# A change to a kernel

A Trainium2 kernel in raw Bass for eight cores. Each change is traced through the code before it is run; then its result is given, and at the end why.

## The inputs

From the reference program:

~~~python
kernel_name = 'mk_decoder_preln_d2_seqx_r8_5ab0f9'
~~~

The reference program's inputs, by name, type and shape, before any split over the cores:

~~~text
x: float32 [2, 256, 512]
ctx_4096: float32 [2, 512, 512]
L0_attn_Wq: float32 [512, 512]
L0_attn_bq: float32 [512]
L0_attn_Wk: float32 [256, 512]
L0_attn_bk: float32 [256]
L0_attn_Wv: float32 [256, 512]
L0_attn_bv: float32 [256]
L0_xattn_x1_scale: float32 [1]
L0_xattn_x1_zp: float32 [1]
L0_xattn_x2_scale: float32 [1]
L0_xattn_x2_zp: float32 [1]
L0_ffn_W: float32 [512, 512]
L0_ffn_b: float32 [512]
L1_attn_w_qkv: float32 [1536, 512]
L1_attn_b_qkv: float32 [1536]
L1_attn_w_out: float32 [512, 512]
L1_attn_b_out: float32 [512]
L1_xattn_Wq: float32 [512, 4096]
L1_xattn_Wk: float32 [512, 1024]
L1_xattn_Wv: float32 [512, 1024]
L1_xattn_Wo: float32 [4096, 512]
L1_xattn_q_norm_w: float32 [128]
L1_xattn_k_norm_w: float32 [128]
L1_ffn_base_W: float32 [512, 512]
L1_ffn_base_b: float32 [512]
L1_ffn_router_W: float32 [15, 512]
L1_ffn_router_b: float32 [15]
L1_ffn_A: float32 [8, 16, 512]
L1_ffn_B: float32 [8, 512, 16]
L1_ffn_expert_map: int32 [15]
~~~

## The kernel

This version passes the check below. Parts that the changes do not touch are left out, as marked.

~~~python
from contextlib import ExitStack
import numpy as np
import concourse.bass as bass
from concourse import mybir
F32 = mybir.dt.float32
BF16 = mybir.dt.bfloat16
I32 = mybir.dt.int32
ALU = mybir.AluOpType
ACT = mybir.ActivationFunctionType
AX = mybir.AxisListType
CORES = 8
P = 128
D = 512
# ... lines 14 to 20 left out
ROWS = SEQ // PER_BATCH
# ... lines 22 to 32 left out
KVH = 8
GQ = 4
# ... lines 35 to 40 left out
PIECE = 1024
PIECES = 10
STAGES = 4
KNS = 3
STEP = 256
EXT = 64
KHI, KLO, QLO, ALI, MAX, MSK = 0, HD, 2 * HD, 3 * HD, 3 * HD + 3, 3 * HD + 5
HALF = P // 2
VW = 32
def self_order(na, extras):
    order = []
    split_at = 0 if na > 1 else 1
    def parts(item):
        return [("part", item, c) for c in range(C)]
# ... lines 55 to 133 left out
A1_PADS = {("turn_q", 0): 2, ("max", 0, 0): 4, ("part", ("project", 2, 0), 0): 3, ("turn_q", 1): 1, ("max", 1, 0): 3}
# ... lines 135 to 148 left out
KVSEQ = [i for items in STRETCHES for i in items]
def decoder_program(nc, x, m0_scales, ctx_n, ctx_t, a0_w, a0_b, wkv, f0_w, f0_b, a1_w, a1_b, a1_wo, a1_bo,
                    x1_wq, x1_wo, x1_qn, x1_kn, f1_w, f1_b, f1_ar, f1_rb, f1_bt, f1_map, own, out):
# ... lines 152 to 154 left out
    def sem(name):
        return ctx.enter_context(nc.semaphore(name))
    with ctx:
# ... lines 158 to 173 left out
        lnrs = sb("lnrs", [P, T])
        lnve = sb("lnve", [P, T])
        neghalf = sb("neghalf", [P, 4])
        tabled = sb("tabled", [P, 1])
        fb = sb("fb", [P, D])
        boutb = sb("boutb", [P, D])
        colb = sb("colb", [P, D])
        HIGH = sb("HIGH", [P, PIECES * PIECE], BF16)
        LOW = sb("LOW", [P, PIECES * PIECE], BF16)
        CXTH, CXTL = (w[:, 0:2 * PIECE].rearrange("p (c n) -> p c n", c=C) for w in (HIGH, LOW))
        WH, WL = (w[:, 2 * PIECE:].rearrange("p (m c n) -> p m c n", m=2, c=C)[:, ::-1] for w in (HIGH, LOW))
        late = HIGH[:].bitcast(F32)
        F1T = late[:, 0:C * D].rearrange("p (c d) -> p c d", c=C)
        AR = late[:, C * D:C * D + C * (P + ROUTES)].rearrange("p (c d) -> p c d", c=C)
# ... lines 188 to 193 stand in the diff
                  for n in (0, 1))
        KTH, KTL = (kv[:, n * part:(n + 1) * part].bitcast(BF16).rearrange("p (h k) -> p h k", h=KVH) for n in (2, 3))
        W0 = kv[:, 0:2 * C * D].rearrange("p (s c m f) -> p s c m f", s=2, c=C, m=4)
        CXN = kv[:, 4096:4096 + CT * D]
        STG = kv[:, 6144:6144 + STAGES * PIECE].rearrange("p (s n) -> p s n", s=STAGES)
        FW = kv[:, 10240:10240 + C * D]
        room = sb("room", [P, ROOM])
        at = [0]
        def take(n):
            at[0] += n
            return room[:, at[0] - n:at[0]]
        W1 = take(G * C * 3 * P).rearrange("p (s c m f) -> p s c m f", s=G, c=C, m=3)
        WO = take(G * D).rearrange("p (g o) -> p g o", g=G)
        brow = take(G * 3 * P)
        nat_at = at[0]
        nat = take(2 * 4 * T * P)
        NAT = nat.rearrange("p (s m n) -> p s m n", s=2, m=4)
        KE = take(2 * T * HG * EXT // 2).bitcast(BF16).rearrange("p (s t e) -> p s t e", s=2, t=T)
        QE = take(2 * T * HG * EXT // 2).bitcast(BF16).rearrange("p (s t e) -> p s t e", s=2, t=T)
        KR = take(2 * 512).bitcast(BF16).rearrange("p (s n) -> p s n", s=2)
        QR = take(2 * 512).bitcast(BF16).rearrange("p (s n) -> p s n", s=2)
        VX = take(3 * T * HG * VW).rearrange("p (s a e) -> p s a e", s=3, e=VW)
        WID = 3 * P
        pe32 = take(RING * 2 * WID)
        PE32 = pe32.rearrange("p (r h k) -> p r h k", r=RING, h=2)
        quant = take(T * D)
        OTS = quant[:, 0:HG // 4 * T * P]
        SET = C * 3 * P
        W1P = [w.bitcast(BF16).rearrange("p (a n) -> p a n", a=2)
               for w in (take(SET), *(room[:, n * SET:(n + 1) * SET] for n in range(G - 1)))]
        att = take(G * T * P)
        ATT = att.rearrange("p (g n) -> p g n", g=G)
        CXQ = att.bitcast(BF16).rearrange("p (k d) -> p k d", k=CT)
        AT = take(T * P).rearrange("p (t f) -> p t f", t=T)
# ... lines 228 to 232 left out
        KN = nat[:, 0:KNS * D].rearrange("p (s d) -> p s d", s=KNS)
        SQJ = nat[:, KNS * D:KNS * D + 4 * P].rearrange("p (s d) -> p s d", s=4)
        used = at[0]
        at[0] = 0
        WQ = take(2 * C * D)
        WO1 = take(GQ * D)
        assert at[0] <= G * C * 3 * P
        at[0] = G * C * 3 * P
        wo_more = take(GQ * D)
        PX = take(2 * KEYS).rearrange("p (j k) -> p j k", j=2)
        assert at[0] <= nat_at
        at[0] = nat_at + 2 * 4 * T * P
        wq_more, wo_last = take(C * D), take(GQ * D)
        PXH, PXL = (take(2 * KEYS).bitcast(BF16).rearrange("p (s j k) -> p s j k", s=2, j=2) for _ in range(2))
# ... lines 247 to 259 stand in the diff
        posk = sb("posk", [P, T])
        albf = sb("albf", [P, 1, T * HG])
        albb = sb("albb", [P, 3, T * HG], BF16)
        qs = sb("qs", [P, 4])
        qsr = sb("qsr", [P, 2])
        qc = sb("qc", [P, 4])
        qa = sb("qa", [P, T])
        qb = sb("qb", [P, T])
        rowc = sb("rowc", [P, T])
        wab = sb("wab", [P, 1])
        wsc = sb("wsc", [P, 2])
        msq = sb("msq", [P, T])
        mab = sb("mab", [P, T])
        rrs = sb("rrs", [P, T])
        amx = sb("amx", [P, T])
# ... lines 275 to 292 left out
        HALVES = [(slice(i * ROWS, (i + 1) * ROWS), slice(i * D // 2, (i + 1) * D // 2)) for i in range(2)]
# ... lines 294 to 313 left out
        acc = ctx.enter_context(nc.psum_tensor("acc", [P, 1024], F32))
        OB = [acc[:, 0:512], acc[:, 512:1024]]
        RB = [TB[0][:], TB[1][:], OB[0], OB[1]]
# ... lines 317 to 328 left out
        m0_affine, m0_shift, m0_q, m0_turned, m0_xqt_a, m0_xqt_d, m0_rows, m0_prod, m0_y = (sem(f"m0_{n}") for n in (
            "affine", "shift", "quantised", "turned", "xqt_act", "xqt_dve", "rowsum", "product", "y"))
        f0_ms, f0_rms, f0_ready, f0_scaled, f0_q, f0_turned, f0_xqt_a, f0_xqt_d, f0_prod, f0_y, f0_gelu, f0_x = (
            sem(f"f0_{n}") for n in ("meansq", "rms", "scales", "scaled", "quantised", "turned", "xqt_act", "xqt_dve", "product", "y",
                                     "gelu", "added"))
        kv_proj, kv_nat, kv_ss, kv_eps, kv_r, kv_kn, kv_turned, kv_kth, kv_ktl, kv_vlow = (sem(f"kv_{n}") for n in (
            "proj", "natural", "squares", "plus_eps", "rms", "normed", "turned", "kt_high", "kt_low", "v_low"))
        cv_proj, cv_high, cv_low = (sem(f"ctx_v_{n}") for n in ("proj", "high", "low"))
        table_in = sem("table_loaded")
        xt_high, xt_low, own_mm, xts_ready, w1_high, w1_low = (sem(n) for n in (
            "xt_high", "xt_low", "own_rows", "xts_ready", "a1_w_high", "a1_w_low"))
        wq_in = [sem(f"wq_in{i}") for i in range(3)]
        wo_in = [sem(f"wo_in{i}") for i in range(3)]
        q_proj, q_nat, q_ss, q_eps, q_fac, q_turned, q_high, q_low = (sem(f"q_{n}") for n in (
            "proj", "natural", "squares", "plus_eps", "factor", "turned", "high", "low"))
# ... lines 344 to 349 stand in the diff
         g_out) = (sem(f"f1_{n}") for n in ("turned", "xt", "logits", "logits_max", "exps", "sel", "sel_turned",
                                            "selT", "w", "wexp", "h", "hT", "y", "oexp", "out"))
        class Steps:
            def __init__(self, eng, s):
                self.eng, self.s, self.n = eng, s, 0
            def __call__(self, ins):
                self.mark(ins)
                self.wait()
            def mark(self, ins):
                self.n += 1
                ins.then_inc(self.s, 1)
            def wait(self):
                self.eng.wait_ge(self.s, self.n)
        class Count:
            def __init__(self, s, base, n):
# ... lines 365 to 367 left out
        class SelfAttention:
            def __init__(self, n, na, extras, pads, before=None):
# ... lines 370 to 373 left out
                ends = {"b_in": 16, "proj": T * sets, "nat": T * sets, "high": 2 * sets + G, "low": sets + G,
                        "turned": sets + 2 * G, "out_act": G, "out_dve": sets + G, "scores": 7 * G, "max": 3 * G,
                        "msplit": G, "exps": 4 * G, "pv": 2 * G, "gathered": G, "o_turned": G, "o": G, "done": G,
# ... lines 377 to 381 left out
                (self.proj, self.nat, self.high, self.low, self.turned, self.out_act, self.out_dve, self.scores,
                 self.max, self.msplit, self.exps, self.pv, self.gathered, self.o_turned, self.o, self.done, self.att_turned,
                 self.att, self.y, self.b_in) = (self.counts[w] for w in (
                     "proj", "nat", "high", "low", "turned", "out_act", "out_dve", "scores", "max", "msplit",
                     "exps", "pv", "gathered", "o_turned", "o", "done", "att_turned", "att", "y", "b_in"))
                kinds = ("turn_k", "turn_q", "turn_m", "turn_o", "turn_att", "colsum", "weight_sum")
                filled = [i[1] if i[0] == "part" else i for i in self.order
                          if i[0] in kinds or (i[0] == "part" and i[2] == 0)]
                self.in_acc = {}
                for i, item in enumerate(self.order):
                    if item[0] == "part" and item[2] == 0:
                        at_ = [o for o in self.order[:i] if o[0] == "exp"][-1:]
                        if at_ and at_[0][2] == 2:
                            self.in_acc[item[1]] = at_[0][1]
# ... lines 396 to 398 left out
                self.highs = [i for i in self.order for _ in range(2 if i[0] == "keys" else 1)
# ... lines 400 to 404 left out
            def home(self, item):
                if item in self.in_acc:
                    return OB[(self.in_acc[item] + 1) % 2]
                return TB[self.bank(item)][:]
            def filled_ahead(self, g):
                return [i for i, at_ in self.in_acc.items() if at_ == g - 1]
# ... lines 411 to 420 left out
            def emptied(self, item):
# ... lines 422 to 429 left out
                if item[0] == "key":
                    return kv_nat, PROJ.index(("proj_k", item[1])) + 1
# ... lines 432 to 438 left out
        PROJ = [i for i in KVSEQ if i[0].startswith("proj")]
        at_inside = len([i for items in STRETCHES[:4] for i in items if i in PROJ])
        PROJ[at_inside:at_inside] = [("proj_k", n) for n in KEYS_INSIDE]
        PROJ_V = [i for i in PROJ if i[0] == "proj_v"]
# ... lines 443 to 446 left out
        def triangles(blocks, mask, n):
            for i in range(2):
                part = slice(i * HALF, (i + 1) * HALF)
                mm = nc.tensor.matmul(blocks[part, :, part], identb[part, part],
                                      mask[part, part].unsqueeze(1).to_broadcast([HALF, n, HALF]), start=False, stop=True)
            return mm
        def self_pe(pe, s):
            na = s.na
            def acc_free(item):
# ... lines 456 to 458 left out
                elif s is a1:
                    pe.wait_ge(*kv_emptied(kv_last(3, 4)))
            def ring_free(item):
# ... lines 462 to 464 left out
                elif s is a1:
# ... lines 466 to 474 left out
            spare = OB[1] if s is a0 else S[3]
            for item in s.order:
                kind = item[0]
                if s is a1 and item == ("max", 0, 1):
                    spare = OB[1]
# ... lines 480 to 482 left out
                if kind == "part":
                    _, filled, c = item
# ... lines 485 to 487 left out
                    if filled[0] == "project":
                        _, st, t = filled
                        nw = na + 2
                        if s is a0:
# ... lines 492 to 508 left out
                    if c == C - 1:
                        mm.then_inc({"project": s.proj.sem, "value": cv_proj, "key": kv_proj}[filled[0]], 1)
# ... lines 511 to 526 left out
                elif kind == "max":
                    _, g, r = item
# ... lines 529 to 537 left out
                    for i in range(n):
                        o = (i + (0 if r == 0 else 2 * (r - 1))) * 2 * P
                        for kt in range(w // P):
                            for half, bank in enumerate(banks):
                                rows = slice(half * EXT, (half + 1) * EXT)
# ... lines 543 to 549 left out
                elif kind == "exp":
                    _, g, r = item
# ... lines 552 to 558 left out
                    for n, (kt, qt) in enumerate(((0, 0), (0, 1), (1, 1))):
                        for hh, bank in enumerate(banks):
                            rows = slice(hh * EXT, (hh + 1) * EXT)
# ... lines 562 to 566 left out
                elif kind == "pv":
                    _, g, half = item
# ... lines 569 to 575 left out
                    if s is a1 and half == 0 and g < 2:
# ... lines 577 to 579 left out
                    for kt in range(T):
                        for j in range(4):
                            r, hh = 2 * half + j // 2, j % 2
                            o = kt * 2 * P
                            mm = nc.tensor.matmul(OB[g % 2][j * VW:(j + 1) * VW, cols + kt * P:cols + T * P],
# ... lines 585 to 588 left out
                elif kind == "turn_o":
# ... lines 590 to 597 left out
                    spare = OB[g % 2]
# ... lines 599 to 605 left out
                elif kind == "out":
                    _, g, t = item
# ... lines 608 to 625 left out
        def split_high(act, n):
            act.wait_ge(piece_in[n % STAGES], 16 * (n // STAGES + 1))
            nc.scalar.copy(HIGH[:, n * PIECE:(n + 1) * PIECE], STG[:, n % STAGES, :]).then_inc(piece_high, 1)
        def split_low(pool, n):
            pool.wait_ge(piece_high, n + 1)
            for o in range(0, PIECE, STEP):
                at_ = slice(n * PIECE + o, n * PIECE + o + STEP)
                sub = nc.gpsimd.tensor_tensor(LOW[:, at_], STG[:, n % STAGES, o:o + STEP], HIGH[:, at_], ALU.subtract)
            sub.then_inc(piece_low, 1)
        def load_table(function):
            nc.scalar.activation(tabled[:], neghalf[:, 0:1], function).then_inc(table_in, 1)
        def weights_high(act, n):
# ... lines 638 to 640 left out
            nc.scalar.copy(W1P[n][:, 0], W1[:, n].rearrange("p c m f -> p (c m f)")).then_inc(w1_high, 1)
        def weights_low(pool, n):
            pool.wait_ge(w1_high, n + 1)
            w = W1[:, n].rearrange("p c m f -> p (c m f)")
            for o in range(0, C * 3 * P, STEP):
                sub = nc.gpsimd.tensor_tensor(W1P[n][:, 1, o:o + STEP], w[:, o:o + STEP], W1P[n][:, 0, o:o + STEP],
                                              ALU.subtract)
            sub.then_inc(w1_low, 1)
        def self_act(act, s, scale):
            na = s.na
            for item in s.order:
                kind = item[0]
                if kind == "keys":
# ... lines 654 to 657 left out
                    nc.scalar.copy(rows_of(KE[:, st % 2], 0, 2),
# ... lines 659 to 662 left out
                    nc.scalar.copy(VX[:, st % 3, :, 0:HD], heads(NAT[:, st % 2, 1])).then_inc(s.high.sem, 1)
# ... lines 664 to 670 left out
                elif kind == "turn_q":
                    n = item[1]
                    act.wait_ge(*s.turned(s.turned_at(item)))
                    nc.scalar.copy(QR[:, n % 2, :], TBb[s.bank(item)]).then_inc(s.out_act.sem, 1)
                elif kind == "exp":
                    _, g, r = item
# ... lines 677 to 682 left out
                elif kind == "gather":
# ... lines 684 to 687 left out
                    nc.scalar.copy(OTS[:], OB[g % 2]).then_inc(s.gathered.sem, 1)
                elif kind == "turn_att":
                    g = item[1]
                    act.wait_ge(*s.att_turned(g + 1))
                    nc.scalar.copy(ATT[:, g, :], TB[s.bank(item)][:, 0:T * P]).then_inc(s.att.sem, 1)
# ... lines 693 to 708 left out
        def self_pool(pool, s):
            na = s.na
            for item in s.order:
# ... lines 712 to 717 left out
                elif item == ("quantise_ctx", 0):
                    pool.wait_ge(ctx_in, 16)
                    pool.wait_ge(qs_ready, 1)
                    for o in range(0, CT * D, 2 * STEP):
                        quantised = nc.gpsimd.tensor_scalar(CXN[:, o:o + 2 * STEP], CXN[:, o:o + 2 * STEP], qsr[:, 1:2],
                                                            qs[:, 3:4], ALU.mult, ALU.add)
                    quantised.then_inc(ctx_q, 1)
                elif item == ("quantise_w", 2):
# ... lines 726 to 728 left out
                    for o in range(0, C * D, 2 * STEP):
                        shifted = nc.gpsimd.tensor_scalar(quantised[:, o:o + 2 * STEP], FW[:, o:o + 2 * STEP], 1.0, -ROUND,
                                                          ALU.mult, ALU.add)
                    shifted.then_inc(w_q, 1)
                elif item == ("quantise_w", 0):
                    pool.wait_ge(small_evac, s.smalls.index(("weight_sum",)) + 1)
                    for o in range(0, C * D, 2 * STEP):
                        rounded = nc.gpsimd.tensor_scalar(FW[:, o:o + 2 * STEP], FW[:, o:o + 2 * STEP], wsc[:, 1:2], ROUND,
                                                          ALU.mult, ALU.add)
                    rounded.then_inc(w_q, 1)
        def self_dve(dve, s, scale, steps):
            na, nw = s.na, s.na + 2
            for item in s.order:
                kind = item[0]
                if kind == "project":
                    _, st, t = item
# ... lines 745 to 754 left out
                elif kind == "low_k":
                    st = item[1]
                    if s is a1:
# ... lines 758 to 761 left out
                    if s is a1:
                        steps.wait()
                    nc.vector.tensor_tensor(rows_of(KE[:, st % 2], KLO)[:, :, 0], heads(NAT[:, st % 2, 0]),
                                            rows_of(KE[:, st % 2], KHI)[:, :, 0], ALU.subtract).then_inc(s.low.sem, 1)
                elif kind == "low_q":
# ... lines 767 to 770 left out
                    nc.vector.scalar_tensor_tensor(out=rows_of(qe, QLO)[:, :, 0],
                                                   in0=heads(NAT[:, (g // na) % 2, s.queries_of(g)]), scalar=scale,
                                                   in1=rows_of(qe, 0)[:, :, 0], op0=ALU.mult, op1=ALU.subtract
# ... lines 774 to 779 left out
                elif kind == "max":
                    _, g, r = item
# ... lines 782 to 788 left out
                    if r == 2:
# ... lines 790 to 793 left out
                        nc.vector.tensor_tensor(rows[:, :, :, MAX + 1], nmax[:, g % 2], rows[:, :, :, MAX],
                                                ALU.subtract).then_inc(s.msplit.sem, 1)
                elif kind == "turn_o":
# ... lines 797 to 800 left out
                    if s is a1 and g > 0:
                        dve.wait_ge(*s.att_turned(g))
                    dst = AT if s is a1 else osc[:]
# ... lines 804 to 806 left out
                    if s is a0:
                        dve.wait_ge(*s.o(g + 1))
                        f0 = (g % na) * 2 * P + (g // na) * P
                        nc.vector.tensor_tensor(X[:, :, f0:f0 + P], X[:, :, f0:f0 + P], osc[:], ALU.add
                                                ).then_inc(s.done.sem, 1)
# ... lines 812 to 816 left out
                elif item == ("quantise_ctx", 2):
                    dve.wait_ge(ctx_q, 2)
                    nc.vector.tensor_scalar(CXQ[:].rearrange("p k d -> p (k d)"), CXN, ROUND + 255.0, ROUND + 128.0,
                                            ALU.min, ALU.subtract).then_inc(ctx_q, 1)
# ... lines 821 to 846 left out
        def project_chunk(bank, m, kt, half, c):
# ... lines 848 to 851 left out
            f = slice(half * 512, (half + 1) * 512)
# ... lines 853 to 857 left out
        def value_high(bank, kt, half):
            return nc.scalar.copy(VH[:, kt, half * 4:half * 4 + 4, :].rearrange("p h d -> p (h d)"), bank)
        def value_low(bank, kt, half):
            v = slice(half * 4, half * 4 + 4)
            return nc.vector.tensor_tensor(VL[:, kt, v, :].rearrange("p h d -> p (h d)"), bank,
                                           VH[:, kt, v, :].rearrange("p h d -> p (h d)"), ALU.subtract)
# ... lines 864 to 866 left out
        def kv_emptied(item):
            kind, n = item
            if kind == "proj_k":
                return kv_nat, PROJ.index(item) + 1
# ... lines 871 to 873 left out
        def kv_pe(pe, items):
            for item in items:
                kind, n = item
                at_ = KVSEQ.index(item)
                if at_ >= 4:
                    pe.wait_ge(*kv_emptied(KVSEQ[at_ - 4]))
# ... lines 880 to 885 left out
                else:
                    m, units = (0, KUNITS) if kind == "proj_k" else (1, VUNITS)
                    project_kv(kv_bank(item), m, *units[n]).then_inc(kv_proj, 1)
        def key_copy(act, item, bank=None):
            n = item[1]
            act.wait_ge(kv_proj, PROJ.index(item) + 1)
            if n >= KNS:
                act.wait_ge(kv_turned, n - KNS + 1)
            nc.scalar.copy(KN[:, n % KNS, :], bank if bank is not None else kv_bank(item)).then_inc(kv_nat, 1)
        def key_squares(act, n):
            act.wait_ge(kv_nat, PROJ.index(("proj_k", n)) + 1)
# ... lines 897 to 901 left out
        def kv_act(act, items):
            for item in items:
# ... lines 904 to 910 left out
                else:
# ... lines 912 to 914 left out
                    else:
                        act.wait_ge(kv_proj, PROJ.index(item) + 1)
                        value_high(kv_bank(item), *VUNITS[n]).then_inc(kv_nat, 1)
        def kv_dve(dve, items):
            for item in items:
                kind, n = item
                if kind == "turn_k":
                    kt, half = KUNITS[n]
                    h, k = slice(half * 4, half * 4 + 4), slice(kt * P, (kt + 1) * P)
                    dve.wait_ge(kv_kth, n + 1)
                    nc.vector.scalar_tensor_tensor(out=KTL[:, h, k], in0=kv_bank(item).rearrange("p (h k) -> p h k", h=4),
                                                   scalar=wqk[:, 0:1], in1=KTH[:, h, k], op0=ALU.mult, op1=ALU.subtract
                                                   ).then_inc(kv_ktl, 1)
                elif kind == "proj_v":
                    dve.wait_ge(kv_nat, PROJ.index(item) + 1)
# ... lines 930 to 941 left out
        def block_stats(dve, s, g):
            dve.wait_ge(*s.done(g + 1))
# ... lines 944 to 966 left out
        def ln_normalise():
            for t in range(T):
                nc.vector.tensor_scalar(XN[:, t, :], X[:, t, :], lnmv[:, t, 0:1], lnrs[:, t:t + 1], ALU.subtract,
# ... lines 970 to 980 left out
        def turned_parts_high(act, n):
            for t in range(T):
                act.wait_ge(ln_turned, T * TURNS[n] + t + 1)
                nc.scalar.copy(XTH[:, :, t * P:(t + 1) * P], turned(t)).then_inc(xt_high, 1)
        def turned_parts_low(dve, n):
            for t in range(T):
                dve.wait_ge(xt_high, T * (TURNS[n] - 1) + t + 1)
                nc.vector.tensor_tensor(XTL[:, :, t * P:(t + 1) * P], turned(t), XTH[:, :, t * P:(t + 1) * P], ALU.subtract
# ... lines 989 to 993 left out
            return (XRING.index(item) + 1) % 2
        def q_bank(h):
            return S[h] if h < 2 else TB[x_bank(("q", h))]
        def qt_bank(h):
            return S[2 + h] if h < 2 else TB[x_bank(("qt", h))]
        def kv_last(bank, stretches=len(STRETCHES)):
            return [i for items in STRETCHES[:stretches] for i in items if KVSEQ.index(i) % 4 == bank][-1]
        def pt_emptied(h, i):
            return (x_ptd, h + 1) if i in PT_DVE else (x_pta, 2 * h + PT_ACT.index(i) + 1)
        def x_emptied(item):
            if item[0] == "q":
                return q_nat, item[1] + 1
            if item[0] == "qt":
                return q_low, item[1] + 1
# ... lines 1008 to 1013 stand in the diff
            def piece(n):
                if n >= STAGES:
                    sp.wait_ge(piece_low, n - STAGES + 1)
                src = ctx_t[n] if n < 2 else wkv[n - 2]
                sp.dma_start(STG[:, n % STAGES, :], src).then_inc(piece_in[n % STAGES], 16)
            def late_loads():
                sp.wait_ge(kv_proj, len(PROJ))
                for dst, src in ((F1T, f1_w), (AR, f1_ar), (BT, f1_bt),
                                 *((f1bb[half], f1_b[cols].partition_broadcast(ROWS)) for half, cols in HALVES)):
                    sp.dma_start(dst, src).then_inc(late_in, 16)
            for t in range(T):
                sp.dma_start(X[:, t, :], x[:, t, :]).then_inc(x_in[t], 16)
            sp.dma_start(W0[:, 0, 0:C // 2], a0_w[0, :, 0:C // 2]).then_inc(a0.w_in[0], 16)
            sp.dma_start(W0[:, 0, C // 2:], a0_w[0, :, C // 2:]).then_inc(a0.w_rest, 16)
# ... lines 1028 to 1055 left out
            sp.dma_start(mapi[:], f1_map).then_inc(f1_small_in, 16)
            sp.wait_ge(*a1.proj(G * T))
            for h in range(2):
                sp.dma_start(WQs[h], x1_wq[h]).then_inc(wq_in[h], 16)
            sp.dma_start(WOs[0], x1_wo[0]).then_inc(wo_in[0], 16)
            sp.wait_ge(*a1.y(T))
            sp.dma_start(WOs[1], x1_wo[1]).then_inc(wo_in[1], 16)
            sp.dma_start(WQs[2], x1_wq[2]).then_inc(wq_in[2], 16)
            sp.dma_start(WOs[2], x1_wo[2]).then_inc(wo_in[2], 16)
            for h in range(3, 5):
                sp.wait_ge(q_proj, h - 2)
                sp.dma_start(WQs[h % 3], x1_wq[h]).then_inc(wq_in[h % 3], 16)
            for h in range(5, KVH + 3):
                if h < KVH:
                    sp.wait_ge(q_proj, h - 2)
# ... lines 1071 to 1079 stand in the diff
            sp.wait_ge(out_done, 32)
        @block.gpsimd
        def _(pool):
            nc.gpsimd.memset(onesb[:], 1.0).then_inc(warm, 1)
            nc.gpsimd.memset(ident[:], 0.0).then_inc(zeroed, 1)
            nc.gpsimd.memset(neghalf[:], -0.5).then_inc(half_set, 1)
            pool.wait_ge(zeroed, 1)
            nc.gpsimd.affine_select(out=ident[:], in_=ident[:], compare_op=ALU.not_equal, fill=1.0, base=0,
                                    pattern=[[-1, P]], channel_multiplier=1).then_inc(consts, 1)
            nc.gpsimd.memset(GEL[:, 0, 0:2 * P], 0.0).then_inc(zeroed, 1)
            pool.wait_ge(half_set, 1)
            ln_pool(pool, 0)
            pool.wait_ge(consts, 1)
            nc.gpsimd.tensor_copy(identb[:], ident[:]).then_inc(identb_done, 1)
            pool.wait_ge(zeroed, 2)
# ... lines 1095 to 1113 left out
            pool.wait_ge(ln_norm, T * NORMS[2] + T)
            for t in range(T):
                for cols in (slice(o, o + STEP) for o in range(0, D, STEP)):
                    add = nc.gpsimd.tensor_tensor(X[:, t, cols], X[:, t, cols], XN[:, t, cols], ALU.add)
            add.then_inc(rows_set, 1)
            kv_pool(pool, STRETCHES[1][2:])
            ln_pool(pool, 3)
            kv_pool(pool, STRETCHES[2])
            weights_low(pool, 1)
            pool.wait_ge(ln_norm, T * NORMS[3] + T)
            pool.wait_ge(bout_in, 32)
            for t in range(T):
                for cols in (slice(o, o + STEP) for o in range(0, D, STEP)):
                    add = nc.gpsimd.tensor_tensor(X[:, t, cols], X[:, t, cols], boutb[:, cols], ALU.add)
            add.then_inc(rows_set, 1)
# ... lines 1129 to 1139 stand in the diff
        def warm_up(n, bank=OB[0]):
            for _ in range(n):
                nc.tensor.matmul(bank.rearrange("p (n k) -> p n k", k=P), onesb[:],
                                 onesb[:].unsqueeze(1).to_broadcast([P, 512 // P, P]), start=True, stop=True)
        @block.tensor
        def _(pe):
            pe.wait_ge(warm, 1)
            warm_up(12)
            pe.wait_ge(consts, 1)
            ln_pe(pe, 0)
            warm_up(3)
            pe.wait_ge(identb_done, 3)
            pe.wait_ge(consts, 6)
            pe.wait_ge(xt_act, T)
            self_pe(pe, a0)
            warm_up(4, OB[1])
# ... lines 1156 to 1158 left out
            pe.wait_ge(*a0.done(G))
# ... lines 1160 to 1247 left out
                qh, ql = QTH[:, h % 2, j * P:(j + 1) * P], QTL[:, h % 2, j * P:(j + 1) * P]
                for k0, k1 in ((0, 512), (512, KEYS)):
                    mm = split_product(pair[j][:, k0:k1], qh, ql, KTH[:, h, k0:k1], KTL[:, h, k0:k1], True, True)
                mm.then_inc(x_sc, 1)
            def turn_probs(h, i):
                b = ring_free(("pt", h, i))
                if i == 0:
                    pe.wait_ge(x_lo, 2 * h + 2)
                for kk in range(2):
                    for a, src in enumerate((PXH, PXL)):
                        for j in range(2):
                            o = ((kk * 2 + a) * 2 + j) * P
                            mm = nc.tensor.transpose(TBb[b][:, o:o + P], src[:, h % 2, j, (2 * i + kk) * P:(2 * i + kk + 1) * P],
                                                     identb[:])
# ... lines 1262 to 1268 stand in the diff
                    pe.wait_ge(*kv_emptied(kv_last(2)))
                if h == 4 and i == 0:
                    pe.wait_ge(kv_vlow, len(PROJ_V))
                pe.wait_ge(*pt_emptied(h, i))
                for kk in range(2):
                    k, slot = 2 * i + kk, (3 * h + i) % 6
                    mm = split_product(OB[0][:, 0:2 * P], VH[:, k, h, :], VL[:, k, h, :], PXT[:, slot, kk, 0, :],
                                       PXT[:, slot, kk, 1, :], k == 0, k == KT_N - 1)
                if i == 2:
                    mm.then_inc(x_pv, 1)
# ... lines 1279 to 1292 stand in the diff
                for i, (_, cols) in enumerate(HALVES):
                    nc.tensor.matmul(own_sum(i), OWN[:, t, :], X[:, t, cols], start=(t == 0), stop=False)
            kv_pe(pe, STRETCHES[5][:2])
            for h in range(2):
                project_q(h)
            kv_pe(pe, STRETCHES[5][2:5])
            for h in range(2):
                turn_q(h)
            kv_pe(pe, STRETCHES[5][5:])
            for j in range(2):
                scores(0, j)
            kv_pe(pe, STRETCHES[6][:2])
            for j in range(2):
                scores(1, j)
            kv_pe(pe, STRETCHES[6][2:])
# ... lines 1308 to 1315 left out
                turn_probs(h, 0)
                if h + 2 < KVH:
                    project_q(h + 2)
                turn_probs(h, 1)
                if h >= 1:
                    project_out(h - 1)
                if h + 2 < KVH:
                    turn_q(h + 2)
                probs_v(h, 0)
                turn_probs(h, 2)
                probs_v(h, 1)
                if h == KVH - 1:
                    residual(1)
            probs_v(KVH - 1, 2)
            project_out(KVH - 1)
# ... lines 1331 to 1337 stand in the diff
                return mm
            for t in range(T):
                by_halves(OWN[:, t, :], X[:, t, :], start=(t == 0))
            by_halves(fold[:], YS)
            warm_up(4, TB[1][:])
            pe.wait_ge(late_in, 80)
            for c in range(C):
                if c % 2 == 0:
                    pe.wait_ge(ln_norm, T * 4 + c // 2 + 1)
                mm = nc.tensor.transpose(S[1][:, c * ROWS:(c + 1) * ROWS], XN1[:, c * P:(c + 1) * P],
                                         ident[0:ROWS, 0:ROWS])
            mm.then_inc(g_turned, 1)
            warm_up(2, TB[1][:])
            pe.wait_ge(g_xt, 1)
            for c in range(C):
# ... lines 1353 to 1370 left out
        def _(act):
            for t in range(T):
                act.wait_ge(ln_turned, t + 1)
                nc.scalar.copy(XT[:, :, t * P:(t + 1) * P], turned(t)).then_inc(xt_act, 1)
# ... lines 1375 to 1382 left out
            nc.scalar.copy(XQT[:, 0:2, :].rearrange("p c n -> p (c n)"), Sb[2][:, 0:512]).then_inc(m0_xqt_a, 1)
# ... lines 1384 to 1392 left out
            nc.scalar.copy(XQT[:, 0:2, :].rearrange("p c n -> p (c n)"), Sb[2][:, 0:512]).then_inc(f0_xqt_a, 1)
# ... lines 1394 to 1407 left out
            nc.scalar.copy(XTS[:].rearrange("p c n -> p (c n)"), S[3][:, 0:C * ROWS]).then_inc(xts_ready, 1)
            def natural(h):
# ... lines 1410 to 1413 left out
                nc.scalar.copy(QN[:, h % 2, :], q_bank(h)[:, 0:2 * XD]).then_inc(q_nat, 1)
            def turned_high(h):
# ... lines 1416 to 1418 left out
                nc.scalar.copy(QTH[:, h % 2, :], qt_bank(h)[:, 0:2 * P]).then_inc(q_high, 1)
# ... lines 1420 to 1424 left out
                                     scale=cq[:, h, j:j + 1], accum_out=xsum[:, h, j:j + 1]).then_inc(x_exp, 1)
            def probs_high(h, j):
                act.wait_ge(x_ri, 2 * h + j + 1)
                if h >= 2:
                    act.wait_ge(x_pt, 3 * (h - 2) + 3)
                nc.scalar.activation(PXH[:, h % 2, j, :], PX[:, j, :], ACT.Copy, scale=xri[:, h, j:j + 1]
                                     ).then_inc(x_hi, 1)
            def probs_turned(h, i):
                act.wait_ge(x_pt, 3 * h + i + 1)
                if h >= 2:
                    act.wait_ge(x_pv, h - 1)
                nc.scalar.copy(PXT[:, (3 * h + i) % 6].rearrange("p k a n -> p (k a n)"), TBb[x_bank(("pt", h, i))]
                               ).then_inc(x_pta, 1)
            def heads_out(h):
# ... lines 1439 to 1445 stand in the diff
            kv_act(act, STRETCHES[5][2:5])
            for h in range(2):
                turned_high(h)
            kv_act(act, STRETCHES[5][5:])
            for j in range(2):
                exps(0, j)
            for j in range(2):
                probs_high(0, j)
            kv_act(act, STRETCHES[6][:2])
# ... lines 1455 to 1461 stand in the diff
                    heads_out(h - 1)
                probs_turned(h, 0)
                if 2 <= h + 1 < KVH:
                    exps(h + 1, 1)
                if h + 2 < KVH:
                    natural(h + 2)
                if h + 1 < KVH:
                    probs_high(h + 1, 0)
                if h + 2 < KVH:
                    turned_high(h + 2)
                if h + 1 < KVH:
                    probs_high(h + 1, 1)
                probs_turned(h, 2)
            heads_out(KVH - 1)
            act.wait_ge(x_y, KVH)
            for _, cols in HALVES:
                nc.scalar.copy(YS[:, cols], OB[1][:, cols]).then_inc(y_evac, 1)
            act.wait_ge(g_turned, 1)
            nc.scalar.copy(XT1[:].rearrange("p c n -> p (c n)"), S[1][:, 0:C * ROWS]).then_inc(g_xt, 1)
# ... lines 1481 to 1484 left out
            nc.scalar.copy(selT, TB[0][0:ROUTES, 0:ROWS]).then_inc(g_selT, 1)
# ... lines 1486 to 1488 left out
        def _(dve):
# ... lines 1490 to 1517 left out
            for a in range(3):
                steps(nc.vector.tensor_copy(albb[:, a, :], albf[:, 0, :]))
                steps(nc.vector.tensor_tensor(albf[:, 0, :], albf[:, 0, :], albb[:, a, :], ALU.subtract))
# ... lines 1521 to 1531 left out
            nc.vector.tensor_scalar(XQ[:, 0, :], TMP[:, 0, :], ROUND + 255.0, ROUND + 128.0, ALU.min, ALU.subtract
                                    ).then_inc(m0_q, 1)
            steps(nc.vector.tensor_scalar(TMP[:, 1, :], TMP[:, 1, :], 0.0, ROUND, ALU.max, ALU.add))
            nc.vector.tensor_scalar(XQ[:, 1, :], TMP[:, 1, :], ROUND + 255.0, ROUND + 128.0, ALU.min, ALU.subtract
# ... lines 1536 to 1570 left out
            nc.vector.tensor_scalar(XQ[:, 0, :], TMP[:, 0, :], ROUND, None, ALU.subtract).then_inc(f0_q, 1)
            dve.wait_ge(f0_scaled, 1)
            steps(nc.vector.tensor_scalar(TMP[:, 1, :], TMP[:, 1, :], -128.0, ROUND, ALU.max, ALU.add))
            nc.vector.tensor_scalar(XQ[:, 1, :], TMP[:, 1, :], ROUND + 127.0, ROUND, ALU.min, ALU.subtract).then_inc(f0_q, 1)
# ... lines 1575 to 1615 left out
            def turned_low(h):
                dve.wait_ge(q_high, h + 1)
                nc.vector.tensor_tensor(QTL[:, h % 2, :], qt_bank(h)[:, 0:2 * P], QTH[:, h % 2, :], ALU.subtract
                                        ).then_inc(q_low, 1)
            def row_max(h, j):
                dve.wait_ge(x_sc, 2 * h + j + 1)
                steps(nc.vector.tensor_reduce(xmx[:, h, j:j + 1], pair[j][:, 0:KEYS], AX.X, ALU.max))
                dve.wait_ge(q_fac, h + 1)
                nc.vector.tensor_scalar(xnb[:, h, j:j + 1], xmx[:, h, j:j + 1], cq[:, h, j:j + 1], -1.0, ALU.mult,
                                        ALU.mult).then_inc(x_nb, 1)
            def invert_sum(h, j):
                dve.wait_ge(x_exp, 2 * h + j + 1)
                nc.vector.reciprocal(xri[:, h, j:j + 1], xsum[:, h, j:j + 1]).then_inc(x_ri, 1)
            def probs_low(h, j):
                dve.wait_ge(x_hi, 2 * h + j + 1)
# ... lines 1631 to 1647 stand in the diff
            kv_dve(dve, STRETCHES[5][2:5])
            for h in range(2):
                turned_low(h)
            kv_dve(dve, STRETCHES[5][5:])
            softmax(0)
            for j in range(2):
# ... lines 1654 to 1662 stand in the diff
                if h + 1 < KVH:
                    probs_low(h + 1, 0)
                if h + 2 < KVH:
# ... lines 1666 to 1671 stand in the diff
            dve.wait_ge(g_oexp, 1)
            nc.vector.tensor_scalar(oexp, expi[:].rearrange("i e r -> i (e r)"), mapf[:, 0:1], None, ALU.is_equal
                                    ).then_inc(g_oexp, 1)
            for i in range(2):
                dve.wait_ge(y_fold, i + 1)
                steps.mark(nc.vector.bn_stats(lnst[0:ROWS, i, :], own_sum(i)))
            steps.wait()
            steps(nc.vector.bn_aggr(lnmv[0:ROWS, 0, :], lnst[0:ROWS].rearrange("p t s -> p (t s)")))
            nc.vector.tensor_scalar(lnve[0:ROWS, 0:1], lnmv[0:ROWS, 0, 1:2], LN_EPS, None, ALU.add).then_inc(ln_var, 1)
            dve.wait_ge(ln_rstd, 6)
            for i, (_, cols) in enumerate(HALVES):
                nc.vector.tensor_scalar(XN1[:, cols], own_sum(i), lnmv[0:ROWS, 0, 0:1], lnrs[0:ROWS, 0:1],
                                        ALU.subtract, ALU.mult).then_inc(ln_norm, 1)
            dve.wait_ge(g_lg, 1)
            nc.vector.tensor_tensor(lg[:, 0:ROUTES], S[2][0:ROWS, 0:ROUTES], rbb[:], ALU.add).then_inc(g_lgd, 1)
# ... lines 1687 to 1700 left out
            nc.vector.tensor_tensor(OUT, OB[0][:, 0:D // 2], f1bb, ALU.add).then_inc(g_out, 1)
def laid_out(inputs):
# ... lines 1703 to 1709 left out
    half = [slice(i * P, (i + 1) * P) for i in range(4)]
# ... lines 1711 to 1716 left out
    shared = {
# ... lines 1718 to 1722 left out
        "x1_wq": a["L1_xattn_Wq"].reshape(C, P, KVH, GQ * XD).transpose(2, 1, 0, 3),
        "x1_wo": a["L1_xattn_Wo"].reshape(KVH, GQ, XD, D).transpose(0, 2, 1, 3),
# ... lines 1725 to 1744 left out
ORDER = ("x", "m0_scales", "ctx_n", "ctx_t", "a0_w", "a0_b", "wkv", "f0_w", "f0_b", "a1_w", "a1_b", "a1_wo", "a1_bo",
         "x1_wq", "x1_wo", "x1_qn", "x1_kn", "f1_w", "f1_b", "f1_ar", "f1_rb", "f1_bt", "f1_map", "own")
# ... lines 1747 to 1758 left out
~~~

## The check

Each version is built for the chip and then run in the instruction-level simulator with its race detector on. The run must end, and the outputs must be finite and agree with the reference within bounds. A version can fail by a data race, a semaphore race, a deadlock, NaN or inf, wrong values, a read of memory that it has not written, or a refusal by the build. The simulator fills memory that was never written with NaN and refuses most reads of bytes that still belong to an earlier tile.

## Change 1, to the kernel above

~~~diff
--- before.py
+++ after.py
@@ -188,6 +188,8 @@
         late_low = LOW[:].bitcast(F32)
         BT = late_low[:, 0:D]
         f1bb = late_low[:, D:D + D // 2]
+        woh, wol = (LOW[:, 3 * D + n * 2 * GQ * D:3 * D + (n + 1) * 2 * GQ * D].rearrange("p (s f) -> p s f", s=2)
+                    for n in (0, 1))
         kv = sb("kv", [P, 4 * KVH * KEYS // 2])
         part = KVH * KEYS // 2
         VH, VL = (kv[:, n * part:(n + 1) * part].bitcast(BF16).rearrange("p (k h d) -> p k h d", k=KT_N, h=KVH)
@@ -247,13 +249,13 @@
         PXT = take(6 * 512).bitcast(BF16).rearrange("p (s k a n) -> p s k a n", s=6, k=2, a=2)
         QN = take(2 * 2 * P).rearrange("p (s n) -> p s n", s=2)
         QTH, QTL = (take(2 * P).bitcast(BF16).rearrange("p (s n) -> p s n", s=2) for _ in range(2))
-        OT = take(2 * 2 * P).rearrange("p (s n) -> p s n", s=2)
+        OTH, OTL = (take(2 * P).bitcast(BF16).rearrange("p (s n) -> p s n", s=2) for _ in range(2))
         XTS = take(C * ROWS).rearrange("p (c n) -> p c n", c=C)
         assert max(at[0], used) <= ROOM, (at[0], used)
         WQs = [WQ[:, 0:C * D], WQ[:, C * D:2 * C * D], wq_more]
         WOs = [WO1, wo_more, wo_last]
         WQs = [w.rearrange("p (c f) -> p c f", c=C) for w in WQs]
-        WOs = [w.rearrange("p (h f) -> p h f", h=GQ) for w in WOs]
+        WOH, WOL = (w.rearrange("p s (h f) -> p s h f", h=GQ) for w in (woh, wol))
         nmax = sb("nmax", [P, 2, 2, HG])
         rinv = sb("rinv", [P, T * HG])
         osc = sb("osc", [P, T, P])
@@ -344,6 +346,7 @@
         x_sc, x_nb, x_exp, x_ri, x_hi, x_lo, x_pt, x_pta, x_ptd, x_pv, x_ot, x_y = (sem(f"x1_{n}") for n in (
             "scores", "neg_max", "exps", "sum_inv", "probs_high", "probs_low", "probs_turned", "pt_act", "pt_dve",
             "pv", "ot", "y"))
+        wo_high_act, wo_high_dve, wo_low, x_otl = (sem(f"x1_{n}") for n in ("wo_high_act", "wo_high_dve", "wo_low", "ot_low"))
         y_evac, y_fold = sem("y_evac"), sem("y_fold")
         late_in, f1_small_in = sem("f1_in"), sem("f1_small_in")
         (g_turned, g_xt, g_lg, g_lgd, g_exp, g_sel, g_selturned, g_selT, g_w, g_wexp, g_h, g_hT, g_y, g_oexp,
@@ -1008,6 +1011,12 @@
             return pt_emptied(*item[1:])
         def own_sum(half):
             return S[2 * half][0:ROWS, HALVES[half][1]]
+        WO_ACT, WO_DVE = slice(0, GQ * D // 2), slice(GQ * D // 2, GQ * D)
+        def out_weights_free(eng, h):
+            eng.wait_ge(wo_in[h % 3], 16 * (h // 3 + 1))
+            eng.wait_ge(kv_proj, len(PROJ))
+            if h >= 2:
+                eng.wait_ge(x_y, h - 1)
         block = ctx.enter_context(nc.Block())
         @block.sync
         def _(sp):
@@ -1071,9 +1080,9 @@
                     sp.dma_start(WQs[h % 3], x1_wq[h]).then_inc(wq_in[h % 3], 16)
                 elif h == KVH:
                     late_loads()
-                if h - 3 >= 3:
-                    sp.wait_ge(x_y, h - 5)
-                    sp.dma_start(WOs[(h - 3) % 3], x1_wo[h - 3]).then_inc(wo_in[(h - 3) % 3], 16)
+                if 3 <= h - 2 < KVH:
+                    sp.wait_ge(wo_low, h - 4)
+                    sp.dma_start(WOs[(h - 2) % 3], x1_wo[h - 2]).then_inc(wo_in[(h - 2) % 3], 16)
             sp.wait_ge(g_out, 1)
             for half, cols in HALVES:
                 sp.dma_start(out[:, cols], OUT[half]).then_inc(out_done, 16)
@@ -1129,11 +1138,22 @@
             self_pool(pool, a1)
             ln_pool(pool, 4)
             kv_pool(pool, STRETCHES[4] + STRETCHES[5])
+            def out_weights_low(h):
+                for done, part in ((wo_high_act, WO_ACT), (wo_high_dve, WO_DVE)):
+                    pool.wait_ge(done, h + 1)
+                    for o in range(part.start, part.stop, STEP):
+                        at_ = slice(o, o + STEP)
+                        sub = nc.gpsimd.tensor_tensor(wol[:, h % 2, at_], WOs[h % 3][:, at_], woh[:, h % 2, at_], ALU.subtract)
+                sub.then_inc(wo_low, 1)
             for h in range(KVH):
                 if h == 2:
                     kv_pool(pool, STRETCHES[6])
+                    out_weights_low(0)
                 pool.wait_ge(q_eps, h + 1)
                 nc.gpsimd.tensor_tensor(cq[:, h, :], ssq[:, h, :], neghalf[:, 0:2], ALU.pow).then_inc(q_fac, 1)
+                if h >= 2:
+                    out_weights_low(h - 1)
+            out_weights_low(KVH - 1)
             pool.wait_ge(ln_var, 6)
             nc.gpsimd.tensor_tensor(lnrs[0:ROWS, 0:1], lnve[0:ROWS, 0:1], neghalf[0:ROWS, 0:1], ALU.pow
                                     ).then_inc(ln_rstd, 1)
@@ -1262,7 +1282,7 @@
                 mm.then_inc(x_pt, 1)
             def probs_v(h, i):
                 if i == 0 and h > 0:
-                    pe.wait_ge(x_ot, h)
+                    pe.wait_ge(x_otl, h)
                 if h == 0 and i == 0:
                     pe.wait_ge(cv_low, len(VALUES))
                     pe.wait_ge(kv_vlow, PROJ_V.index(("proj_v", 9)) + 1)
@@ -1279,14 +1299,16 @@
             def project_out(h):
                 if h == 0:
                     pe.wait_ge(*kv_emptied(kv_last(3)))
-                pe.wait_ge(x_ot, h + 1)
-                pe.wait_ge(wo_in[h % 3], 16 * (h // 3 + 1))
+                pe.wait_ge(x_otl, h + 1)
+                pe.wait_ge(wo_low, h + 1)
+                products = ((OTH, WOH), (OTL, WOH), (OTH, WOL))
                 for j in range(2):
-                    for half in range(2):
-                        o = j * P + half * ROWS
-                        mm = nc.tensor.matmul(OB[1][half * ROWS:(half + 1) * ROWS, :], OT[:, h % 2, o:o + ROWS],
-                                              WOs[h % 3][:, 2 * half + j, :], start=(h == 0 and j == 0),
-                                              stop=(h == KVH - 1 and j == 1))
+                    for n, (o_half, w_half) in enumerate(products):
+                        for half in range(2):
+                            o = j * P + half * ROWS
+                            mm = nc.tensor.matmul(OB[1][half * ROWS:(half + 1) * ROWS, :], o_half[:, h % 2, o:o + ROWS],
+                                                  w_half[:, h % 2, 2 * half + j, :], start=(h == 0 and j == 0 and n == 0),
+                                                  stop=(h == KVH - 1 and j == 1 and n == 2))
                 mm.then_inc(x_y, 1)
             def residual(t):
                 pe.wait_ge(x_exp, 2 * KVH)
@@ -1331,7 +1353,7 @@
             for i, (_, cols) in enumerate(HALVES):
                 pe.wait_ge(y_evac, i + 1)
                 nc.tensor.matmul(own_sum(i), fold[:], YS[:, cols], start=False, stop=True).then_inc(y_fold, 1)
-            pe.wait_ge(x_ot, KVH)
+            pe.wait_ge(x_otl, KVH)
             def by_halves(lhsT, rhs, start=False, stop=False):
                 for half, cols in HALVES:
                     mm = nc.tensor.matmul(OB[0][half, 0:D // 2], lhsT, rhs[:, cols], start=start, stop=stop)
@@ -1439,7 +1461,10 @@
                 act.wait_ge(x_pv, h + 1)
                 if h >= 2:
                     act.wait_ge(x_y, h - 1)
-                nc.scalar.copy(OT[:, h % 2, :], OB[0][:, 0:2 * P]).then_inc(x_ot, 1)
+                nc.scalar.copy(OTH[:, h % 2, :], OB[0][:, 0:2 * P]).then_inc(x_ot, 1)
+            def out_weights_high(h):
+                out_weights_free(act, h)
+                nc.scalar.copy(woh[:, h % 2, WO_ACT], WOs[h % 3][:, WO_ACT]).then_inc(wo_high_act, 1)
             kv_act(act, STRETCHES[5][:2])
             for h in range(2):
                 natural(h)
@@ -1455,7 +1480,10 @@
             for j in range(2):
                 exps(1, j)
             kv_act(act, STRETCHES[6][2:])
+            out_weights_high(0)
             for h in range(KVH):
+                if h + 1 < KVH:
+                    out_weights_high(h + 1)
                 if 2 <= h + 1 < KVH:
                     exps(h + 1, 0)
                 if h >= 1:
@@ -1631,17 +1659,28 @@
                 dve.wait_ge(x_ri, 2 * h + j + 1)
                 nc.vector.scalar_tensor_tensor(out=PXL[:, h % 2, j, :], in0=PX[:, j, :], scalar=xri[:, h, j:j + 1],
                                                in1=PXH[:, h % 2, j, :], op0=ALU.mult, op1=ALU.subtract).then_inc(x_lo, 1)
+            def heads_out_low(h):
+                dve.wait_ge(x_ot, h + 1)
+                nc.vector.tensor_tensor(OTL[:, h % 2, :], OB[0][:, 0:2 * P], OTH[:, h % 2, :], ALU.subtract
+                                        ).then_inc(x_otl, 1)
             def probs_turned(h, i):
                 dve.wait_ge(x_pt, 3 * h + i + 1)
                 if h >= 2:
                     dve.wait_ge(x_pv, h - 1)
                 nc.vector.tensor_copy(PXT[:, (3 * h + i) % 6].rearrange("p k a n -> p (k a n)").bitcast(F32),
                                       TB[x_bank(("pt", h, i))][:]).then_inc(x_ptd, 1)
+            def out_weights_high(h):
+                out_weights_free(dve, h)
+                nc.vector.tensor_copy(woh[:, h % 2, WO_DVE], WOs[h % 3][:, WO_DVE]).then_inc(wo_high_dve, 1)
             def softmax(h):
                 for j in range(2):
                     row_max(h, j)
-                for j in range(2):
-                    invert_sum(h, j)
+                if h >= 2:
+                    heads_out_low(h - 2)
+                invert_sum(h, 0)
+                if h >= 2:
+                    out_weights_high(h)
+                invert_sum(h, 1)
             kv_dve(dve, STRETCHES[5][:2])
             for h in range(2):
                 q_factors(h)
@@ -1654,9 +1693,14 @@
                 probs_low(0, j)
             softmax(1)
             kv_dve(dve, STRETCHES[6])
+            out_weights_high(0)
             for h in range(KVH):
                 if 2 <= h + 1 < KVH:
                     softmax(h + 1)
+                elif h >= 1:
+                    heads_out_low(h - 1)
+                if h == 0:
+                    out_weights_high(1)
                 if h + 2 < KVH:
                     q_factors(h + 2)
                 probs_turned(h, 1)
@@ -1666,6 +1710,7 @@
                     turned_low(h + 2)
                 if h + 1 < KVH:
                     probs_low(h + 1, 1)
+            heads_out_low(KVH - 1)
             dve.wait_ge(f1_small_in, 32)
             dve.wait_ge(consts, 6)
             nc.vector.tensor_copy(mapf[:], mapi[:]).then_inc(g_oexp, 1)
~~~

### Trace

1. Hunks in order.
 - LOW gains views `woh, wol`: BF16 columns from 3*D, two slots each.
 - `OT` (fp32) becomes `OTH, OTL` (BF16). `WOs` keeps only its flat fp32 form, and `WOH, WOL` are head views of woh and wol.
 - New semaphores: `wo_high_act, wo_high_dve, wo_low, x_otl`.
 - `WO_ACT`, `WO_DVE` and `out_weights_free(eng, h)` wait on wo_in, kv_proj and, for h >= 2, x_y.
 - SP: loads of heads 3..7 move one trip earlier and wait on wo_low instead of x_y.
 - Pool: `out_weights_low`, interleaved with the cq powers.
 - PE: `probs_v` waits x_otl. `project_out` waits x_otl and wo_low and issues three products. The tail waits x_otl.
 - ACT: `heads_out` writes OTH. `out_weights_high` is added before the loop and at its top.
 - DVE: `heads_out_low`, `out_weights_high`, a reordered `softmax`, and calls in the loop and tail.

2. Layout of LOW. It has 10*1024 = 10240 BF16 columns. BT takes fp32 0..511, which is BF16 0..1023. f1bb takes fp32 512..767, which is BF16 1024..1535. woh is 1536..5631 (2*4*512 = 4096 columns) and wol is 5632..9727. The views are disjoint and in range. Each slot holds GQ*D = 2048 columns, and `"p s (h f) -> p s h f"` gives f = 512, which suits `w_half[:, h % 2, 2 * half + j, :]`.

3. Do woh and wol overwrite projection pieces still being read? The readers are the kv projections on PE. Both copies first run `eng.wait_ge(kv_proj, len(PROJ))`, attached to the projection matmuls. The Trainium skill's TensorE page states that matmuls complete in program order, so earlier readers of LOW on PE are finished too. Pool writes each half of wol only after that half's high count, so it inherits the guard. This is closed by the kv_proj wait.

4. OTH and OTL. Each takes 2*P = 256 fp32 columns = 512 BF16, as two slots of 256. Together they use 512 fp32 columns, exactly what OT used. ROOM does not grow.

5. Operands. ACT and DVE read OB[0] in PSUM and write SBUF. The DVE subtract has one PSUM and one SBUF input, so the one-PSUM-input rule holds. The Pool subtract is all SBUF: WOs fp32, woh and wol BF16, the same form as `split_low`. The matmuls now use BF16 on both sides. All are legal.

6. OB[0] hand-over. `heads_out(h)` waits x_pv h+1 and increments x_ot. `heads_out_low(h)` waits x_ot h+1, so the two readers do not collide in the bank. PE's `probs_v(h, 0)` waits `x_otl, h`, hence behind both. The tail use of OB[0] waits x_otl 8. That is ordered.

7. OB[1] accumulation. start is set only at h == 0, j == 0, n == 0, once per half. With T*P = 256 and two halves per P, ROWS = 64, so the halves are partitions 0..63 and 64..127, in different quadrants. The first-matmul clear of one half leaves the other alone. Order per half: n = 0 starts, n = 1, 2 add, then j = 1. stop comes only at the end. Correct.

8. SP loads. In `range(5, 11)`: h = 5 waits wo_low 1 and loads head 3 into slot 0; h = 7 waits wo_low 3 and loads head 5 into slot 2; h = 9 waits wo_low 5 and loads head 7 into slot 1; h = 10 loads nothing. wo_low k means Pool has finished head k-1, after both high copies of it. Slot reuse is covered, and the wo_in waits of the earlier level have been passed before the next DMA on that semaphore.

9. Slot reuse of woh. Head 2 writes slot 0, last read by `project_out(0)`. The guard is `if h >= 2: eng.wait_ge(x_y, h - 1)`, i.e. x_y >= 1 for head 2. The count fits the slot: no overwrite. The question left is whether x_y can reach 1 while the engines stand at that wait.

10. ACT by hand.
 - Before the loop: `out_weights_high(0)` waits wo_in[0] 16 and kv_proj; no x_y wait.
 - Trip h = 0: `out_weights_high(1)`, no x_y wait. No exps and no heads_out, since `if h >= 1` is false. Then probs_turned(0, 0), natural(2), probs_high(1, 0), turned_high(2), probs_high(1, 1), probs_turned(0, 2).
 - Trip h = 1: the first statement is `if h + 1 < KVH: out_weights_high(h + 1)`, so head 2, which waits x_y >= 1. Only afterwards come `exps(2, 0)` and `heads_out(h - 1)`, which is heads_out(0).

11. Who raises x_y to 1? Only `mm.then_inc(x_y, 1)` at the end of `project_out(0)`, called in PE's trip h = 1. It has the wait `pe.wait_ge(x_otl, h + 1)`, that is x_otl >= 1. x_otl is raised by DVE's `heads_out_low`, whose first call is heads_out_low(0) inside softmax(2), behind `dve.wait_ge(x_ot, h + 1)` with x_ot >= 1. x_ot is raised only by `heads_out`. Its calls are the loop call for h >= 1 and `heads_out(KVH - 1)` after the loop. The first is heads_out(0) in ACT's trip 1, behind the blocked wait.

12. Could heads_out(0) be issued earlier, or the wait be met by something else? The sequencer runs its stream in order, and a wait on ACT holds what follows on ACT. The printed ACT lines between kv_act and the loop body contain no heads_out. The later x_y use, `act.wait_ge(x_y, KVH)`, fits one increment per head, eight in all, so no hidden extra increment is implied. The cycle stands: ACT at x_y >= 1, PE short of x_y for want of x_otl, DVE at x_ot >= 1, and x_ot queued behind ACT's wait.

13. Remaining places. DVE trip h = 1: softmax(2) does the row maxima, heads_out_low(0), invert_sum(2, 0), then out_weights_high(2). There the low half comes before the x_y wait, so DVE's own order is sound; even so its invert_sum(2, 0) needs ACT's exps(2, 0), also behind the blocked wait. Pool trip 2: kv_pool, out_weights_low(0), cq[2], out_weights_low(1) need only highs 0 and 1, which exist by then. Pool trip 3 then needs head 2's high copies, which ACT never writes.

14. Weighing. Layout, slot counts, PSUM groups and DMA reuse close. The ACT order does not: at h = 1 the slot-free wait for head 2 precedes the heads_out(0) that the awaited product depends on. It is independent of timing and no data fault is seen ahead of it. The forecast is a deadlock in the simulator, with ACT, DVE, PE, Pool and then SP stopped.

Verdict before the run: it deadlocks (chance of passing: 3 in 100).

### Result

The version deadlocked.

~~~text
DeadlockException: Deadlock detected!
simulate(): machine quiescent with 36 timeline(s) still parked — deadlock:
  core 0 I-112: parked on SemWait { wait: SyncWait { sync_type: semaphore, id: 184, ant_name: Some("q_proj"), wait_mode: sem_ge_imm, wait_value: Some(5), wait_reg: None }, receive_overhead_ns: 0 }
  core 0 I-2530: parked on SemWait { wait: SyncWait { sync_type: semaphore, id: 199, ant_name: Some("x1_pt_act"), wait_mode: sem_ge_imm, wait_value: Some(3), wait_reg: None }, receive_overhead_ns: 29 }
  core 0 I-3616: parked on SemWait { wait: SyncWait { sync_type: semaphore, id: 203, ant_name: Some("x1_y"), wait_mode: sem_ge_imm, wait_value: Some(1), wait_reg: None }, receive_overhead_ns: 8 }
[cut]
~~~

## Trying a fix

Steps 10 to 12 found it: x1_y >= 1 is ACT's wait for head 2. x1_pt_act >= 3 is PE wanting probs_turned(1, 0), also behind it; q_proj >= 5 is SP's. The copy must follow heads_out(h - 1) and probs_turned(h, 0); the trip's end does. The message is cut.

~~~diff
--- before.py
+++ after.py
@@ -1483,6 +1483,4 @@
             out_weights_high(0)
             for h in range(KVH):
-                if h + 1 < KVH:
-                    out_weights_high(h + 1)
                 if 2 <= h + 1 < KVH:
                     exps(h + 1, 0)
@@ -1501,4 +1499,6 @@
                     probs_high(h + 1, 1)
                 probs_turned(h, 2)
+                if h + 1 < KVH:
+                    out_weights_high(h + 1)
             heads_out(KVH - 1)
             act.wait_ge(x_y, KVH)
~~~

At the end of trip h, ACT has passed probs_turned(h, 2), whose turns PE issues after project_out(h - 1), so x_y >= h needs nothing queued later on ACT. The high half of head h + 1 is first needed by Pool's `out_weights_low(h + 1)`, and on PE for project_out(h + 1), two trips on. DVE's own x_y wait is satisfied through probs_turned(h, 0). Counts and slots stay as they were. The remaining risk is a left-out PE line or a fault that the deadlock hid. Chance of passing: 86 in 100.

The patched version passed the check.

The run confirms that moving the copy cures the fault: the patched version passed (not run on a chip), and every wait and count of the change stays. It gives up the copy's place ahead of the trip's `exps` and `heads_out`. By the printed lines, directly after `probs_turned(h, 0)` would likely also do; no run tested that. That the pt_act wait is PE's ring wait rests on left-out lines. The message names no engine, but DVE's own wait for x1_y >= 1 stands behind `heads_out_low(0)`, which needs ACT's `heads_out(0)`, so the parked wait is ACT's.

## Why change 1 failed

An engine's instructions behind a wait cannot satisfy that wait; the rule comes from the code and the message. Before the change ACT made no copies of the output weights, and its `x_y` wait in `heads_out` asked only for a product that PE issues two trips earlier. A chip would be harmed: the Trainium skill's page on debugging hangs lists unsatisfiable semaphore waits as a cause.

The trace in hindsight. Steps 10 and 11 decided it: head 2's copy in ACT's trip 1 stands above `heads_out(0)`.

Step 12 is false in "PE short of x_y for want of x_otl". PE stops earlier, likely at the ring wait for x1_pt_act 3 before `turn_probs(1, 1)`, and so does not reach `project_out(0)`. The verdict of step 14 is not affected, since that count also lies behind ACT's wait. A copy placed between `heads_out(h - 1)` and `probs_turned(h, 0)` would therefore likely still deadlock; the patched version puts it below both.

Step 12's "DVE at x_ot >= 1" rests on left-out score lines; the printed message does not show it. Step 13 misses Pool's earlier stop: trip 3 first waits for `q_eps` 4, which by the names comes from DVE's `q_factors(3)`, queued after `softmax(2)`; the body of `q_factors` is left out. The slot counts of steps 8 and 9 recount correctly.

To carry over. When a prefetch copy into a two-slot buffer is placed in an engine's loop, check that the slot-free wait for head h + 1 comes after every instruction on that same engine that the awaited product depends on, including those that only free a bank for work queued ahead of it.
